# A change to a kernel

A Trainium2 kernel in Tile. Each change is traced through the code before it is run; then its result is given, and at the end why.

## The kernel

This version passes the check below.

~~~python
import math
from contextlib import ExitStack
import concourse.bass as bass
import concourse.tile as tile
from concourse import mybir
from concourse.masks import make_identity
from concourse._compat import with_exitstack
F32 = mybir.dt.float32
F16 = mybir.dt.float16
AF = mybir.ActivationFunctionType
OP = mybir.AluOpType
AX = mybir.AxisListType
P = 128
QR = 32
NQR = P // QR
NEG = 9000000000000000.0
EPS = 1e-5
EARLY = 3
@with_exitstack
def kernel_body(
    ctx: ExitStack,
    tc: tile.TileContext,
    x: bass.AP,
    adj: bass.AP,
    w_l0: bass.AP,
    e_l0: bass.AP,
    bias_l0: bass.AP,
    theta: bass.AP,
    bias_l1: bass.AP,
    psi_w: bass.AP,
    psi_b: bass.AP,
    phi1_w: bass.AP,
    phi1_b: bass.AP,
    phi2_w: bass.AP,
    phi2_b: bass.AP,
    q_w: bass.AP,
    k_w: bass.AP,
    v_w: bass.AP,
    out: bass.AP,
):
    nc = tc.nc
    B, N, D = x.shape
    NT = N // P
    NE = e_l0.shape[1]
    NK = NE // P
    NQ = B // 2
    const = ctx.enter_context(tc.tile_pool(name="const", bufs=1))
    xpool = ctx.enter_context(tc.tile_pool(name="xpool", bufs=NQ // 2))
    stats = ctx.enter_context(tc.tile_pool(name="stats", bufs=NQ + 2))
    psum = ctx.enter_context(tc.tile_pool(name="psum", bufs=8, space=bass.MemoryType.PSUM))
    work = ctx.enter_context(tc.tile_pool(name="work", bufs=4))
    bounce = ctx.enter_context(tc.tile_pool(name="bounce", bufs=4, space=bass.MemoryType.DRAM))
    def bank(name):
        return psum.tile([P, 512], F32, tag="bank", name=name)
    def tiles(ap):
        return ap.rearrange("p (t f) -> p t f", f=D)
    def blk(t):
        return slice(t * P, (t + 1) * P)
    def square_tile(name):
        return const.tile([P, NT, N], F32, tag="square", name=name, bufs=4)
    def crossed(ap):
        return ap.rearrange("p (a b c) -> p b a c", a=NT, b=NQR)
    def split(ap):
        return ap.rearrange("p (a b c) -> p a b c", a=NT, b=NQR)
    def load_crossed(dst, src):
        for b in range(NQR):
            nc.sync.dma_start(dst[:, b, :], src.rearrange("(a b c) w -> b a c w", a=NT, c=QR)[b])
    adj_s = square_tile("adj_s")
    adj_r = adj.rearrange("(t p) j -> p t j", p=P)
    for t in range(NT):
        nc.sync.dma_start(adj_s[:, t, :], adj_r[:, t, :])
    xt = []
    for q in range(NQ // 2):
        xt.append(xpool.tile([P, 2, NT, D], F32, tag="x", name=f"x_{q}"))
    def load_x(b):
        return nc.sync.dma_start(xt[b // 2][:, b % 2], x[b].rearrange("(t p) f -> p t f", p=P))
    def load_rows(ap, name):
        o = ap.shape[0] // P
        w = const.tile([P, o, ap.shape[1]], F32, name=name)
        nc.sync.dma_start(w, ap.rearrange("(o f) g -> f o g", f=P))
        return w
    def load_bcast(ap, name):
        w = const.tile([P, D], F32, name=name)
        nc.sync.dma_start(w, bass.AP(tensor=ap.tensor, offset=ap.offset, ap=[[0, P], [1, D]]))
        return w
    def spread(w, n):
        return w[:, None, :].to_broadcast([P, n, D])
    load_x(0)
    load_x(1)
    w0 = const.tile([P, 2, D], F32, name="w0")
    nc.sync.dma_start(w0, w_l0.rearrange("o f g -> f o g"))
    ecol = const.tile([P, NK], F32, name="ecol")
    nc.sync.dma_start(ecol, e_l0.rearrange("o (k p) -> p (o k)", p=P))
    elast = const.tile([P, 1], F32, name="elast")
    nc.sync.dma_start(elast, bass.AP(tensor=e_l0.tensor, offset=e_l0.offset + NE - 1, ap=[[0, P], [1, 1]]))
    for b in range(2, 8):
        load_x(b)
    b0 = load_bcast(bias_l0, "b0")
    qw = load_rows(q_w, "qw")[:, 0, :]
    kw = load_rows(k_w, "kw")[:, 0, :]
    for b in range(8, B // 2):
        load_x(b)
    th = load_rows(theta, "th")
    b1 = load_bcast(bias_l1, "b1")
    psi = load_rows(psi_w, "psi")[:, 0, :]
    psib = load_bcast(psi_b, "psib")
    phi1 = load_rows(phi1_w, "phi1")
    phi1b = const.tile([P, 1], F32, name="phi1b")
    nc.sync.dma_start(phi1b, phi1_b.rearrange("(p o) -> p o", o=1))
    phi2 = load_rows(phi2_w, "phi2")[:, 0, :]
    phi2b = load_bcast(phi2_b, "phi2b")
    vw = load_rows(v_w, "vw")[:, 0, :]
    prep_scope = ExitStack()
    prep = prep_scope.enter_context(tc.tile_pool(name="prep", bufs=1))
    by_source = tc.manual_schedule(engines={mybir.EngineType.PE, mybir.EngineType.DVE,
                                            mybir.EngineType.Activation, mybir.EngineType.Pool})
    by_source.__enter__()
    cols = prep.tile([P, N], F16, name="cols")
    nc.gpsimd.iota(cols, pattern=[[1, N]], base=0, channel_multiplier=0,
                   allow_small_or_imprecise_dtypes=True)
    rows = prep.tile([P, NT], F32, name="rows")
    nc.gpsimd.iota(rows, pattern=[[P, NT]], base=0, channel_multiplier=1,
                   allow_small_or_imprecise_dtypes=True)
    ident = const.tile([P, P], F32, name="ident")
    make_identity(nc, ident)
    identh = prep.tile([P, P], F16, name="identh")
    nc.gpsimd.tensor_copy(identh, ident)
    eps = const.tile([P, 1], F32, name="eps")
    nc.vector.memset(eps, EPS)
    nc.scalar.activation(prep.tile([P, 1], F32, name="roots"), eps, AF.Sqrt)
    zero = const.tile([P, 1], F32, name="zero")
    nc.vector.memset(zero, 0.0)
    ones = const.tile([P, P], F32, name="ones")
    nc.vector.memset(ones, 1.0)
    upto = prep.tile([P, NT, N], F16, name="upto")
    for t in range(NT):
        nc.vector.tensor_scalar(upto[:, t, :], cols, rows[:, t : t + 1], None, OP.is_ge)
    shift, scale = {}, {}
    def ln_stats(q, hold=False):
        st = stats.tile([P, NT, 2, 3], F32, tag="bn", name=f"bn_{q}", bufs=4)
        for k in range(NT):
            b, t = divmod(2 * k, NT)
            ins = nc.vector.bn_stats(st[:, k].rearrange("p e s -> p (e s)"),
                                     xt[q][:, b, t : t + 2, :].rearrange("p t f -> p f t"))
            if hold:
                tc.keep_in_program_order(ins)
        sd = stats.tile([P, NT, 2], F32, tag="sd", name=f"sd_{q}", bufs=4)
        nc.scalar.activation(sd, st[:, :, :, 2], AF.Sqrt, bias=eps, scale=1.0 / D)
        rs = stats.tile([P, NT, 2], F32, tag="rs", name=f"rs_{q}")
        nc.vector.reciprocal(rs, sd)
        sh = stats.tile([P, NT, 2], F32, tag="sh", name=f"sh_{q}")
        nc.vector.scalar_tensor_tensor(sh, st[:, :, :, 1], -1.0, rs, OP.mult, OP.mult)
        shift[q] = sh.rearrange("p k e -> p (k e)")
        scale[q] = rs.rearrange("p k e -> p (k e)")
    def normed(q, on_act=True):
        h = work.tile([P, 2, NT, D], F32, tag="h", name=f"h_{q}", bufs=3)
        for b in range(2):
            for t in range(NT):
                i = b * NT + t
                if on_act:
                    nc.scalar.activation(h[:, b, t, :], xt[q][:, b, t, :], AF.Relu,
                                         bias=shift[q][:, i : i + 1], scale=scale[q][:, i : i + 1])
                else:
                    nc.vector.tensor_scalar(h[:, b, t, :], xt[q][:, b, t, :], scale[q][:, i : i + 1],
                                            shift[q][:, i : i + 1], OP.mult, OP.add)
            if not on_act:
                nc.scalar.activation(h[:, b], h[:, b], AF.Relu)
        return h
    def feature_major(name):
        return work.tile([P, NQR, 2, P], F32, tag="hT", name=name, bufs=4)
    def transposed_by_pe(h, name):
        hT = feature_major(name)
        for b in range(2):
            p = bank(f"p_{name}_{b}")
            for t in range(NT):
                nc.tensor.transpose(p[:, blk(t)], h[:, b, t, :], ident)
            nc.scalar.copy(hT[:, :, b, :].rearrange("p b (a c) -> p b a c", c=QR), crossed(p))
        return hT
    def transposed(h, name):
        hb = late.tile([P, NQR, 2, NT, QR], F32, tag="hb", name=f"hb_{name}", bufs=2)
        for b in range(2):
            nc.vector.transpose(hb[:, :, b].rearrange("p j t r -> p t j r"),
                                h[:, b].rearrange("p t (j c) -> p t j c", c=QR))
        d = bounce.tile([NQR, QR, NQR, 2 * P], F32, tag="d", name=f"d_{name}")
        for i in range(NQR):
            nc.sync.dma_start(d[:, :, i, :].rearrange("j c e -> c j e"),
                              hb[i * QR : (i + 1) * QR].rearrange("c j b t r -> c j (b t r)"))
        hT = feature_major(name)
        nc.sync.dma_start(hT.rearrange("p i b n -> p (i b n)"), d.rearrange("j c i e -> (j c) (i e)"))
        return hT
    H = N // 2
    sums = {}
    def sum_steps(mat, name, eng=nc.gpsimd):
        a11, a12 = mat[:, 0:2, 0:H], mat[:, 2:4, 0:H]
        a21, a22 = mat[:, 0:2, H:N], mat[:, 2:4, H:N]
        extra = const.tile([P, 3, 2, H], F32, tag="sums", name=f"sums_{name}", bufs=3)
        s2, s3, s4 = extra[:, 0], extra[:, 1], extra[:, 2]
        sums[name] = {1: a11, 2: a12, 3: s4, 4: a22, 5: a21, 6: s2, 7: s3}
        for out, op, p, q in ((s3, OP.subtract, a11, a21), (a21, OP.add, a21, a22),
                              (s2, OP.subtract, a21, a11), (s4, OP.subtract, a12, s2)):
            tc.keep_in_program_order(eng.tensor_tensor(out, p, q, op))
            yield
    def right_blocks(half, name, engs):
        t = work.tile([P, 4, 2, D], F32, tag="rt", name=f"rt_{name}", bufs=2)
        b11, b12, b21, b22 = half(0, 0), half(0, 1), half(1, 0), half(1, 1)
        engs[0].tensor_sub(t[:, 0], b12, b11)
        engs[1].tensor_sub(t[:, 1], b22, t[:, 0])
        engs[2].tensor_sub(t[:, 2], b22, b12)
        engs[3].tensor_sub(t[:, 3], b21, t[:, 1])
        return {1: b11, 2: b21, 3: b22, 4: t[:, 3], 5: t[:, 0], 6: t[:, 1], 7: t[:, 2]}
    ORDER = ((1, "a", True), (6, "c", True), (5, "d", True), (7, "c", False), (2, "a", False),
             (4, "c", False), (3, "d", False))
    def products(name, form, left, right, evict):
        banks = {}
        for k, g, first in ORDER:
            if first:
                banks[g] = bank(f"p_{name}_{g}")
            form(banks[g], left[k], right[k], first)
            evict(k, banks[g])
            yield
    def by_feature(p, a, b, first):
        for k in range(2):
            nc.tensor.matmul(p[:, :H], b[:, k, :], a[:, k, :], start=(first and k == 0),
                             stop=(k == 1), skip_group_check=True)
    def by_token(p, a, b, first):
        for i in range(2):
            for k in range(2):
                nc.tensor.matmul(p[:, i * D : (i + 1) * D], a[:, k, blk(i)], b[:, k, :],
                                 start=(first and i == 0 and k == 0), stop=(k == 1),
                                 skip_group_check=True)
    def mixed(name, left, right, dst):
        m1 = work.tile([P, 3, H], F32, tag="u", name=f"u_{name}", bufs=2)
        def evict(k, p):
            p = p[:, :H]
            if k == 1:
                nc.scalar.copy(m1[:, 0], p)
            elif k == 6:
                nc.vector.tensor_add(m1[:, 1], p, m1[:, 0])
            elif k == 7:
                nc.vector.tensor_add(m1[:, 2], p, m1[:, 0])
            elif k == 5:
                return
            elif k == 2:
                nc.scalar.copy(dst[:, 0, :H], p)
            elif k == 4:
                nc.vector.tensor_add(dst[:, 0, H:], p, m1[:, 0])
            elif k == 3:
                nc.vector.tensor_add(dst[:, 1, :H], p, m1[:, 1])
        def evict2(k, p):
            evict(k, p)
            if k == 5:
                held.append(p)
            if k == 7:
                nc.vector.tensor_add(dst[:, 1, H:], held[0][:, :H], m1[:, 2])
        held = []
        return products(name, by_feature, left, right, evict2)
    def at(hT, b):
        return lambda t: hT[:, t, b, :]
    def columns(xT):
        return lambda t: xT[:, blk(t)]
    def projected(name, *terms):
        p = bank(name)
        for t in range(NT):
            for i, (hT, w) in enumerate(terms):
                nc.tensor.matmul(p[:, blk(t)], hT(t), w, start=(i == 0),
                                 stop=(i == len(terms) - 1))
        return tiles(p)
    def right_of(q):
        g = early[q][1]
        return right_blocks(lambda J, b: g[:, 2 * J : 2 * J + 2, b, :], f"g_{q}", [nc.gpsimd] * 4)
    def pair_tile(name):
        return work.tile([P, 2 * N + 2 * NT], F32, tag="pair", name=name, bufs=5)[:, : 2 * N]
    early = {}
    def layer0_first(q):
        ln_stats(q, hold=q in (2, 3, 4))
        yield
        h = normed(q)
        yield
        hT = (transposed_by_pe if q < EARLY else transposed)(h, f"hT0_{q}")
        yield
        if q >= EARLY:
            yield
        g = pair_tile(f"g_{q}").rearrange("p (t b f) -> p t b f", t=NT, b=2)
        for b in range(2):
            pg = projected(f"p_g_{q}_{b}", (at(hT, b), w0[:, 1, :]))
            nc.scalar.copy(g[:, :, b, :], pg)
        early[q] = hT, g
    def transpose_square(src, dst, name):
        for j in range(NT):
            p = bank(f"p_{name}_{j}")
            for i in range(NT):
                nc.tensor.transpose(p[:, blk(i)], src[:, i, blk(j)], ident)
            nc.scalar.copy(dst[:, j, :], p)
    adjT = prep.tile([P, NT, N], F32, name="adjT")
    cheb = square_tile("cheb")
    def cheb_rows(i):
        p = bank(f"p_cheb_{i}")
        for t in range(NT):
            nc.tensor.matmul(p, adjT[:, t, blk(i)], adj_s[:, t, :], start=(t == 0), stop=(t == NT - 1))
        nc.scalar.mul(cheb[:, i, :], p, 2.0)
        nc.gpsimd.tensor_sub(cheb[:, i, blk(i)], cheb[:, i, blk(i)], ident)
    first = {q: layer0_first(q) for q in range(NQ)}
    m = prep.tile([P, NT, N], F16, name="m")
    rc = prep.tile([P, NT], F32, name="rc")
    for t in range(NT):
        nc.vector.tensor_scalar(m[:, t, :], adj_s[:, t, :], 0.0, None, OP.is_gt, OP.add,
                                accum_out=rc[:, t : t + 1])
    rch = prep.tile([P, NT], F16, name="rch")
    nc.vector.tensor_copy(rch, rc)
    att = square_tile("att")
    for t in range(NT):
        nc.gpsimd.tensor_scalar(att[:, t, :], m[:, t, :], -1.0, -NEG, OP.add, OP.mult)
    pt = [bank(f"p_adjT_{j}") for j in range(NT)]
    for t in range(NT):
        for j in range(NT):
            nc.tensor.transpose(pt[j][:, blk(t)], adj_s[:, t, blk(j)], ident)
    for j in range(NT):
        nc.scalar.copy(adjT[:, j, :], pt[j])
    adjT_d = bounce.tile([N, N], F32, tag="adjT", name="adjT_d", bufs=1)
    nc.sync.dma_start(adjT_d.rearrange("(t p) w -> p t w", p=P), adjT)
    pi = bank("p_incl")
    for t in range(NT):
        for s in range(t + 1):
            nc.tensor.matmul(pi[:, t : t + 1], upto[:, s, blk(t)], rch[:, s : s + 1],
                             start=(s == 0), stop=(s == t))
    pc = bank("p_count")
    for t in range(NT):
        nc.tensor.matmul(pc, rch[:, t : t + 1].to_broadcast([P, P]), upto[:, t, :],
                         start=(t == 0), stop=(t == NT - 1))
    incl = prep.tile([P, NT], F32, name="incl")
    nc.vector.tensor_copy(incl, pi[:, :NT])
    before = prep.tile([P, NT], F32, name="before")
    nc.vector.tensor_sub(before, incl, rc)
    befh = prep.tile([P, NT], F16, name="befh")
    nc.vector.tensor_scalar(befh, before, float(NE), None, OP.min)
    cheb_rows(0)
    of_row = prep.tile([P, NT, NE], F16, name="of_row")
    pb = bank("p_before")
    pg = [bank(f"p_row_{kk}") for kk in range(NK)]
    for t in range(NT):
        s = prep.tile([P, NE], F16, tag="lt", name=f"lt_{t}", bufs=2)
        nc.vector.tensor_scalar(s, cols[:, :NE], incl[:, t : t + 1], None, OP.is_lt)
        nc.vector.scalar_tensor_tensor(of_row[:, t, :], cols[:, :NE], before[:, t : t + 1], s,
                                       OP.is_ge, OP.mult)
        for kk in range(NK):
            nc.tensor.matmul(pg[kk], of_row[:, t, blk(kk)], m[:, t, :], start=(t == 0), stop=(t == NT - 1))
    for kk in range(NK):
        for t in range(NT):
            nc.tensor.matmul(pb[:, kk : kk + 1], of_row[:, t, blk(kk)], befh[:, t : t + 1],
                             start=(t == 0), stop=(t == NT - 1))
    row_of = prep.tile([P, NK], F32, name="row_of")
    col_of = prep.tile([P, NK], F32, name="col_of")
    at_row = prep.tile([P, NK, N], F32, name="at_row")
    at_rowh = prep.tile([P, NK, N], F16, name="at_rowh")
    at_col = prep.tile([P, NK, N], F32, name="at_col")
    at_colh = prep.tile([P, NK, N], F16, name="at_colh")
    ecoln = prep.tile([P, NK], F32, name="ecoln")
    nc.vector.tensor_scalar(ecoln, ecol, -1.0, None, OP.mult)
    elastn = prep.tile([P, 1], F32, name="elastn")
    nc.vector.tensor_scalar(elastn, elast, -1.0, None, OP.mult)
    for kk in range(NK):
        s = prep.tile([P, N], F16, tag="scr", name=f"scr_r{kk}", bufs=2)
        nc.vector.tensor_scalar(s, pc, rows[:, kk : kk + 1], None, OP.is_le, OP.add,
                                accum_out=row_of[:, kk : kk + 1])
    bk = prep.tile([P, NK], F32, name="bk")
    nc.vector.tensor_copy(bk, pb[:, :NK])
    for kk in range(NK):
        w = prep.tile([P, N], F32, tag="scan", name=f"scan_{kk}", bufs=1)
        nc.vector.tensor_tensor_scan(w, pg[kk], zero.to_broadcast([P, N]), bk[:, kk : kk + 1], OP.add, OP.add)
        s = prep.tile([P, N], F16, tag="scr", name=f"scr_c{kk}", bufs=2)
        nc.vector.tensor_scalar(s, w, rows[:, kk : kk + 1], None, OP.is_le, OP.add,
                                accum_out=col_of[:, kk : kk + 1])
    for kk in range(NK):
        nc.vector.tensor_scalar(at_rowh[:, kk, :], cols, row_of[:, kk : kk + 1], None, OP.is_equal)
        nc.vector.tensor_scalar(at_colh[:, kk, :], cols, col_of[:, kk : kk + 1], -1.0, OP.is_equal, OP.mult)
    for kk in range(NK):
        nc.vector.tensor_scalar(at_row[:, kk, :], cols, row_of[:, kk : kk + 1], None, OP.is_equal)
        nc.vector.tensor_scalar(at_col[:, kk, :], cols, col_of[:, kk : kk + 1],
                                ecoln[:, kk : kk + 1], OP.is_equal, OP.mult)
    cheb_rows(1)
    next(first[0])
    next(first[0])
    diag = prep.tile([P, NT, P], F32, name="diag")
    least = prep.tile([P, NT], F32, name="least")
    total = prep.tile([P, NT], F32, name="total")
    scores = {}
    def score_rows(t):
        ph = bank(f"p_first_{t}")
        for kk in range(NK):
            nc.tensor.matmul(ph, at_rowh[:, kk, blk(t)], at_colh[:, kk, :], start=(kk == 0), stop=False)
        nc.tensor.matmul(ph, identh, m[:, t, :], start=False, stop=True)
        pv = bank(f"p_val_{t}")
        for kk in range(NK):
            nc.tensor.matmul(pv, at_row[:, kk, blk(t)], at_col[:, kk, :], start=(kk == 0), stop=(kk == NK - 1))
        scores[t] = ph, pv
    def softmax_rows(t):
        ph, pv = scores[t]
        u = prep.tile([P, N], F32, tag="u", name=f"u_{t}", bufs=2)
        nc.vector.scalar_tensor_tensor(u, ph, elastn, att[:, t, :], OP.mult, OP.add)
        nc.vector.tensor_add(u, pv, u)
        nc.vector.tensor_reduce(least[:, t : t + 1], u, axis=AX.X, op=OP.min)
        nc.scalar.activation(u, u, AF.Exp, bias=least[:, t : t + 1], scale=-1.0,
                             accum_out=total[:, t : t + 1])
        return u
    def scaled_rows(t, u):
        nc.vector.reciprocal(total[:, t : t + 1], total[:, t : t + 1])
        nc.scalar.mul(split(att[:, t, :]), crossed(u), total[:, t : t + 1])
        own = split(att[:, t, :])[:, :, t, :]
        d = diag[:, t, :].rearrange("p (b c) -> p b c", c=QR)
        nc.gpsimd.tensor_mul(d, own, ident.rearrange("p (b c) -> p b c", c=QR))
        nc.gpsimd.tensor_sub(own, own, d)
    score_rows(0)
    score_rows(1)
    u = softmax_rows(0)
    next(first[0])
    score_rows(2)
    for t in range(1, NT):
        un = softmax_rows(t)
        scaled_rows(t - 1, u)
        u = un
        if t == 1:
            score_rows(3)
            next(first[0], None)
            rights = {0: right_of(0)}
            cheb_rows(2)
    scaled_rows(NT - 1, u)
    attT = square_tile("attT")
    transpose_square(att, attT, "attT")
    cheb_rows(3)
    next(first[1])
    for _ in sum_steps(attT, "att", nc.vector):
        pass
    adiag = const.tile([P, N], F32, name="adiag")
    p = bank("p_adiag")
    for t in range(NT):
        nc.tensor.matmul(p[:, blk(t)], ones, diag[:, t, :], start=True, stop=True)
    nc.scalar.copy(adiag, p)
    next(first[1])
    by_source.__exit__(None, None, None)
    th12 = const.tile([P, 2, D], F32, name="th12")
    nc.gpsimd.tensor_add(th12, th[:, 1:3, :], th[:, 3:5, :])
    p = bank("p_qk_t")
    nc.tensor.transpose(p[:, blk(0)], qw, ident)
    nc.tensor.transpose(p[:, blk(1)], kw, ident)
    qkT = prep.tile([P, 2, D], F32, name="qkT")
    nc.scalar.copy(qkT, tiles(p)[:, :2, :])
    p = bank("p_qk")
    nc.tensor.matmul(p[:, :D], qkT[:, 0, :], qkT[:, 1, :], start=True, stop=True)
    qk = const.tile([P, D], F32, name="qk")
    nc.scalar.copy(qk, p[:, :D])
    prep_scope.close()
    late = ctx.enter_context(tc.tile_pool(name="late", bufs=4))
    for q in range(NQ // 2, NQ):
        xt.append(late.tile([P, 2, NT, D], F32, tag="x", name=f"x_{q}", bufs=NQ // 2))
    def straight(hT, b, scale, name):
        s = late.tile([P, N], F32, tag="hs", name=name, bufs=2)
        src = hT[:, :, b, :].rearrange("p b (a c) -> p a b c", c=QR)
        if scale is None:
            nc.gpsimd.tensor_copy(split(s), src)
        else:
            nc.gpsimd.tensor_mul(split(s), src, split(scale))
        return s
    def loads(q):
        for b in (2 * q, 2 * q + 1):
            tc.keep_in_program_order(load_x(b))
        yield
    def layer0(q):
        hT = early[q][0]
        hd = [straight(hT, b, adiag, f"hd_{q}_{b}") for b in range(2)]
        x11 = xt[q][:, 0, 0:2, :]
        nc.gpsimd.tensor_add(x11, x11, spread(b0, 2))
        right = rights.pop(q, None) or right_of(q)
        yield
        def x_of(I, b):
            return xt[q][:, b, 2 * I : 2 * I + 2, :]
        def diagonal(p, I, b, first):
            for i in range(2):
                nc.tensor.matmul(p[:, i * D : (i + 1) * D], hd[b][:, blk(2 * I + i)], w0[:, 0, :],
                                 start=(first and i == 0), stop=True, skip_group_check=True)
        u = work.tile([P, 3, 2, D], F32, tag="u", name=f"u_l0_{q}", bufs=2)
        held = {}
        def evict(k, p):
            pv = p[:, :H].rearrange("p (i f) -> p i f", i=2)
            if k == 1:
                nc.vector.tensor_add(u[:, 0], pv, spread(b0, 2))
                nc.gpsimd.tensor_add(x_of(1, 0), x_of(1, 0), u[:, 0])
            elif k == 6:
                nc.vector.tensor_add(u[:, 1], pv, u[:, 0])
                nc.gpsimd.tensor_add(x_of(0, 1), x_of(0, 1), u[:, 1])
            elif k == 5:
                held["d"] = pv
            elif k == 7:
                nc.vector.tensor_add(u[:, 2], pv, u[:, 0])
                nc.vector.tensor_add(u[:, 2], held["d"], u[:, 2])
                nc.gpsimd.tensor_add(x_of(1, 1), x_of(1, 1), u[:, 2])
            elif k == 2:
                diagonal(p, 0, 0, False)
                nc.vector.tensor_add(x_of(0, 0), pv, x_of(0, 0))
            elif k == 4:
                diagonal(p, 1, 0, False)
                nc.vector.tensor_add(x_of(1, 0), pv, x_of(1, 0))
            elif k == 3:
                diagonal(p, 0, 1, False)
                nc.vector.tensor_add(x_of(0, 1), pv, x_of(0, 1))
        for _ in products(f"l0_{q}", by_token, sums["att"], right, evict):
            pass
        p = bank(f"p_l0_{q}_e")
        diagonal(p, 1, 1, True)
        nc.vector.tensor_add(x_of(1, 1), p[:, :H].rearrange("p (i f) -> p i f", i=2), x_of(1, 1))
        ln_stats(q)
    def layer1(q):
        h = normed(q)
        yield
        hT = transposed(h, f"hT1_{q}")
        right = right_blocks(lambda J, b: h[:, b, 2 * J : 2 * J + 2, :], f"h_{q}", [nc.gpsimd] * 4)
        yield
        x1T = pair_tile(f"x1T_{q}").rearrange("p (b w) -> p b w", b=2)
        x2T = pair_tile(f"x2T_{q}").rearrange("p (b w) -> p b w", b=2)
        mixes = (mixed(f"x1T_{q}", sums["adj"], right, x1T), mixed(f"x2T_{q}", sums["cheb"], right, x2T))
        for _ in zip(*mixes):
            pass
        hs = [straight(hT, b, None, f"hs_{q}_{b}") for b in range(2)]
        yield
        for b in range(2):
            po = projected(f"p_l1_{q}_{b}", (columns(hs[b]), th[:, 0, :]), (columns(x1T[:, b]), th12[:, 0, :]),
                           (columns(x2T[:, b]), th12[:, 1, :]))
            y = late.tile([P, NT, D], F32, tag="y", name=f"y1_{q}_{b}", bufs=2)
            nc.vector.tensor_add(y, po, spread(b1, NT))
            nc.vector.scalar_tensor_tensor(xt[q][:, b], y, 0.0, xt[q][:, b], OP.max, OP.add)
        ln_stats(q)
    def layer2(q):
        h = normed(q)
        yield
        hT = transposed(h, f"hT2_{q}")
        yield
        yield
        feat = []
        for b in range(2):
            pf = projected(f"p_feat_{q}_{b}", (at(hT, b), psi))
            feat.append(late.tile([P, NT, D], F32, tag="y", name=f"feat_{q}_{b}", bufs=2))
            nc.vector.tensor_add(feat[b], pf, spread(psib, NT))
            nc.scalar.activation(feat[b], feat[b], AF.Relu)
        yield
        right = right_blocks(lambda J, b: feat[b][:, 2 * J : 2 * J + 2, :], f"feat_{q}", [nc.gpsimd] * 4)
        msgT = pair_tile(f"msgT_{q}").rearrange("p (b w) -> p b w", b=2)
        for _ in mixed(f"msgT_{q}", sums["sq"], right, msgT):
            pass
        nc.gpsimd.tensor_add(xt[q], xt[q], phi2b[:, None, None, :].to_broadcast([P, 2, NT, D]))
        yield
        h1T = pair_tile(f"h1T_{q}").rearrange("p (b w) -> p b w", b=2)
        for b in range(2):
            ph = bank(f"p_phi1_{q}_{b}")
            nc.tensor.matmul(ph, phi1[:, 1, :], hT[:, :, b, :], start=True, stop=False)
            nc.tensor.matmul(ph, phi1[:, 0, :], msgT[:, b], start=False, stop=True)
            nc.scalar.activation(crossed(h1T[:, b]), split(ph), AF.Relu, bias=phi1b)
        yield
        for b in range(2):
            po = projected(f"p_l2_{q}_{b}", (columns(h1T[:, b]), phi2))
            nc.vector.tensor_add(xt[q][:, b], po, xt[q][:, b])
        ln_stats(q)
    def layer3(q):
        h = normed(q, on_act=False)
        yield
        hT = transposed(h, f"hT3_{q}")
        yield
        yield
        for b in range(2):
            pp = bank(f"p_qkh_{q}_{b}")
            nc.tensor.matmul(pp, qk, hT[:, :, b, :], start=True, stop=True)
            both = work.tile([P, 2 * N + 2 * NT], F32, tag="pair", name=f"qkh_hv_{q}_{b}", bufs=5)
            qkh = both[:, :N]
            nc.vector.tensor_copy(crossed(qkh), split(pp))
            pv = projected(f"p_hv_{q}_{b}", (at(hT, b), vw))
            hv = both[:, N : N + NT * (D + 1)].rearrange("p (t f) -> p t f", f=D + 1)
            nc.gpsimd.memset(hv[:, :, D : D + 1], 1.0)
            nc.vector.tensor_copy(hv[:, :, :D], pv)
            yield
            ex = square_tile(f"ex_{q}_{b}")
            for t in range(NT):
                ps = bank(f"p_score_{q}_{b}_{t}")
                nc.tensor.matmul(ps, hT[:, t, b, :], qkh, start=True, stop=True)
                nc.scalar.activation(ex[:, t, :], ps, AF.Tanh, scale=1.0 / (8.0 * math.sqrt(D)))
            for t in range(NT):
                nc.scalar.activation(ex[:, t, :], ex[:, t, :], AF.Exp, scale=8.0)
                eng = nc.gpsimd if t % 2 else nc.vector
                eng.tensor_mul(ex[:, t, :], ex[:, t, :], adjTx[0][:, t, :])
            yield
            rsum = stats.tile([P, NT], F32, tag="rsum", name=f"rsum_{q}_{b}", bufs=4)
            for i0 in range(0, NT, 2):
                po = bank(f"p_av_{q}_{b}_{i0}").rearrange("p (i f) -> p i f", i=2)
                for i in range(2):
                    for t in range(NT):
                        nc.tensor.matmul(po[:, i, : D + 1], ex[:, t, blk(i0 + i)], hv[:, t, :],
                                         start=(t == 0), stop=(t == NT - 1))
                nc.vector.reciprocal(rsum[:, i0 : i0 + 2], po[:, :, D])
                for i in range(2):
                    xi = xt[q][:, b, i0 + i, :]
                    nc.vector.scalar_tensor_tensor(xi, po[:, i, :D], rsum[:, i0 + i : i0 + i + 1], xi,
                                                   OP.mult, OP.add)
            nc.sync.dma_start(out[2 * q + b].rearrange("(t p) f -> p t f", p=P), xt[q][:, b])
    adjTx = []
    def square():
        sq = square_tile("sq")
        load_crossed(sq, adj)
        adjTx.append(square_tile("adjTx"))
        load_crossed(adjTx[0], adjT_d)
        yield
        for i in range(NT):
            s = late.tile([P, N], F32, tag="hs", name=f"sq_{i}", bufs=2)
            nc.gpsimd.tensor_mul(split(s), crossed(sq[:, i, :]), crossed(sq[:, i, :]))
            nc.gpsimd.tensor_copy(sq[:, i, :], s)
        yield from sum_steps(sq, "sq")
    def late_sums():
        for name, mat in (("adj", adj_s), ("cheb", cheb)):
            yield from sum_steps(mat, name)
    next(first[2])
    next(first[3])
    waiting = [[layer0(q)] for q in range(NQ)]
    next(waiting[0][0])
    for q in range(NQ // 2, NQ):
        waiting[q - NQ // 2].append(loads(q))
    for q in range(1, NQ):
        waiting[max(q - 4, 0)].append(first[q])
    waiting[3].append(late_sums())
    waiting += [[layer1(q)] for q in range(NQ)]
    waiting[NQ + 6].append(square())
    for layer in (layer2, layer3):
        waiting += [[layer(q)] for q in range(NQ)]
    active = []
    while waiting or active:
        if waiting:
            active += waiting.pop(0)
        active = [g for g in active if next(g, active) is not active]
_INS = [
    "x", "adj", "L0_gnn_W", "L0_gnn_e", "L0_gnn_bias", "L1_gnn_Theta1", "L1_gnn_bias",
    "L2_gnn_psi_w", "L2_gnn_psi_b", "L2_gnn_phi1_w", "L2_gnn_phi1_b", "L2_gnn_phi2_w",
    "L2_gnn_phi2_b", "L3_gnn_q", "L3_gnn_k", "L3_gnn_v",
]
_OUTS = [((32, 512, 128), "float32")]
def kernel(**inputs):
    import numpy as _np
    import concourse.bacc as _bacc
    import concourse.tile as _tile
    from concourse import mybir as _mybir
    from concourse.bass_utils import run_bass_kernel_spmd as _run
    nc = _bacc.Bacc("TRN2", target_bir_lowering=False, num_devices=1)
    arrays, args = {}, []
    for name in _INS:
        a = _np.ascontiguousarray(inputs[name])
        arrays[f"in_{name}_dram"] = a
        args.append(nc.dram_tensor(f"in_{name}_dram", a.shape, _mybir.dt.from_np(a.dtype), kind="ExternalInput").ap())
    for i, (shape, dtype) in enumerate(_OUTS):
        dt = _mybir.dt.from_np(_np.dtype(dtype))
        args.append(nc.dram_tensor(f"out_{i}_dram", shape, dt, kind="ExternalOutput").ap())
    with _tile.TileContext(nc) as tc:
        kernel_body(tc, *args)
    r = _run(nc, [arrays], core_ids=[0])
    got = tuple(r.results[0][f"out_{i}_dram"] for i in range(len(_OUTS)))
    return got[0]
~~~

## The check

Each version is built for the chip and then run in the instruction-level simulator with its race detector on. The run must end, and the outputs must be finite and agree with the reference within bounds. A version can fail by a data race, a semaphore race, a deadlock, NaN or inf, wrong values, a read of memory that it has not written, or a refusal by the build. The simulator fills memory that was never written with NaN and refuses most reads of bytes that still belong to an earlier tile. Tile gives a tile its slot at its first write; tiles of one tag take their slots in the order in which the code first writes them, while other ready work may be reordered; a deadlock over slots is found when the kernel is built. The race detector takes semaphore waits and drains, with what follows from them, as order. Queue order serves between TensorE's matmuls and transposes, except in the row-tile case below; on another engine it does not order a compute instruction's write after an earlier compute instruction's read, whatever the distance. It also counts as data races, when nothing orders them, two engines on one PSUM bank and 32-partition quadrant, reads included; two matmuls from different row tiles of one tiling mode into one bank and quadrant; and two Pool instructions in which different Q7 cores both read or both write the same 16 partitions, the cores being counted from each operand's start partition. A wait on an engine's compute instruction covers its earlier compute instructions. Most reads of SBUF or PSUM bytes last written under another tensor's name are refused, padding included.

## Change 1, to the kernel above

~~~diff
--- before.py
+++ after.py
@@ -137,6 +137,9 @@
         nc.vector.tensor_scalar(upto[:, t, :], cols, rows[:, t : t + 1], None, OP.is_ge)
     shift, scale = {}, {}
     def ln_stats(q, hold=False):
+        for _ in stats_steps(q, hold):
+            pass
+    def stats_steps(q, hold=False):
         st = stats.tile([P, NT, 2, 3], F32, tag="bn", name=f"bn_{q}", bufs=4)
         for k in range(NT):
             b, t = divmod(2 * k, NT)
@@ -144,38 +147,53 @@
                                      xt[q][:, b, t : t + 2, :].rearrange("p t f -> p f t"))
             if hold:
                 tc.keep_in_program_order(ins)
+        yield
         sd = stats.tile([P, NT, 2], F32, tag="sd", name=f"sd_{q}", bufs=4)
         nc.scalar.activation(sd, st[:, :, :, 2], AF.Sqrt, bias=eps, scale=1.0 / D)
+        yield
         rs = stats.tile([P, NT, 2], F32, tag="rs", name=f"rs_{q}")
         nc.vector.reciprocal(rs, sd)
         sh = stats.tile([P, NT, 2], F32, tag="sh", name=f"sh_{q}")
         nc.vector.scalar_tensor_tensor(sh, st[:, :, :, 1], -1.0, rs, OP.mult, OP.mult)
         shift[q] = sh.rearrange("p k e -> p (k e)")
         scale[q] = rs.rearrange("p k e -> p (k e)")
-    def normed(q, on_act=True):
-        h = work.tile([P, 2, NT, D], F32, tag="h", name=f"h_{q}", bufs=3)
+    def normed_tile(q):
+        return work.tile([P, 2, NT, D], F32, tag="h", name=f"h_{q}", bufs=3)
+    def normed_steps(q, h):
         for b in range(2):
             for t in range(NT):
                 i = b * NT + t
-                if on_act:
-                    nc.scalar.activation(h[:, b, t, :], xt[q][:, b, t, :], AF.Relu,
-                                         bias=shift[q][:, i : i + 1], scale=scale[q][:, i : i + 1])
-                else:
-                    nc.vector.tensor_scalar(h[:, b, t, :], xt[q][:, b, t, :], scale[q][:, i : i + 1],
-                                            shift[q][:, i : i + 1], OP.mult, OP.add)
-            if not on_act:
-                nc.scalar.activation(h[:, b], h[:, b], AF.Relu)
+                nc.scalar.activation(h[:, b, t, :], xt[q][:, b, t, :], AF.Relu,
+                                     bias=shift[q][:, i : i + 1], scale=scale[q][:, i : i + 1])
+                yield
+    def normed(q, on_act=True):
+        h = normed_tile(q)
+        if on_act:
+            for _ in normed_steps(q, h):
+                pass
+            return h
+        for b in range(2):
+            for t in range(NT):
+                i = b * NT + t
+                nc.vector.tensor_scalar(h[:, b, t, :], xt[q][:, b, t, :], scale[q][:, i : i + 1],
+                                        shift[q][:, i : i + 1], OP.mult, OP.add)
+            nc.scalar.activation(h[:, b], h[:, b], AF.Relu)
         return h
     def feature_major(name):
         return work.tile([P, NQR, 2, P], F32, tag="hT", name=name, bufs=4)
     def transposed_by_pe(h, name):
         hT = feature_major(name)
-        for b in range(2):
-            p = bank(f"p_{name}_{b}")
+        for _ in pe_steps(h, name, hT):
+            pass
+        return hT
+    def pe_steps(h, name, hT):
+        ps = [bank(f"p_{name}_{b}") for b in range(2)]
+        for b in range(2):
             for t in range(NT):
-                nc.tensor.transpose(p[:, blk(t)], h[:, b, t, :], ident)
+                nc.tensor.transpose(ps[b][:, blk(t)], h[:, b, t, :], ident)
+        yield
+        for b, p in enumerate(ps):
             nc.scalar.copy(hT[:, :, b, :].rearrange("p b (a c) -> p b a c", c=QR), crossed(p))
-        return hT
     def transposed(h, name):
         hb = late.tile([P, NQR, 2, NT, QR], F32, tag="hb", name=f"hb_{name}", bufs=2)
         for b in range(2):
@@ -194,10 +212,10 @@
         a11, a12 = mat[:, 0:2, 0:H], mat[:, 2:4, 0:H]
         a21, a22 = mat[:, 0:2, H:N], mat[:, 2:4, H:N]
         extra = const.tile([P, 3, 2, H], F32, tag="sums", name=f"sums_{name}", bufs=3)
-        s2, s3, s4 = extra[:, 0], extra[:, 1], extra[:, 2]
-        sums[name] = {1: a11, 2: a12, 3: s4, 4: a22, 5: a21, 6: s2, 7: s3}
-        for out, op, p, q in ((s3, OP.subtract, a11, a21), (a21, OP.add, a21, a22),
-                              (s2, OP.subtract, a21, a11), (s4, OP.subtract, a12, s2)):
+        s1, s2, s4 = extra[:, 0], extra[:, 1], extra[:, 2]
+        sums[name] = {1: a11, 2: a12, 3: s4, 4: a22, 5: s1, 6: s2, 7: a21}
+        for out, op, p, q in ((s1, OP.add, a21, a22), (s2, OP.subtract, s1, a11),
+                              (a21, OP.subtract, a11, a21), (s4, OP.subtract, a12, s2)):
             tc.keep_in_program_order(eng.tensor_tensor(out, p, q, op))
             yield
     def right_blocks(half, name, engs):
@@ -272,34 +290,39 @@
         return work.tile([P, 2 * N + 2 * NT], F32, tag="pair", name=name, bufs=5)[:, : 2 * N]
     early = {}
     def layer0_first(q):
-        ln_stats(q, hold=q in (2, 3, 4))
-        yield
+        if q >= 4:
+            ln_stats(q)
+            yield
         h = normed(q)
         yield
         hT = (transposed_by_pe if q < EARLY else transposed)(h, f"hT0_{q}")
         yield
         if q >= EARLY:
             yield
+        for _ in project_steps(q, hT):
+            pass
+    def project_steps(q, hT):
         g = pair_tile(f"g_{q}").rearrange("p (t b f) -> p t b f", t=NT, b=2)
-        for b in range(2):
-            pg = projected(f"p_g_{q}_{b}", (at(hT, b), w0[:, 1, :]))
-            nc.scalar.copy(g[:, :, b, :], pg)
+        pg = [projected(f"p_g_{q}_{b}", (at(hT, b), w0[:, 1, :])) for b in range(2)]
+        yield
+        for b in range(2):
+            nc.scalar.copy(g[:, :, b, :], pg[b])
         early[q] = hT, g
-    def transpose_square(src, dst, name):
+    def transpose_rows(banks, src, t):
         for j in range(NT):
-            p = bank(f"p_{name}_{j}")
-            for i in range(NT):
-                nc.tensor.transpose(p[:, blk(i)], src[:, i, blk(j)], ident)
-            nc.scalar.copy(dst[:, j, :], p)
+            nc.tensor.transpose(banks[j][:, blk(t)], src[:, t, blk(j)], ident)
     adjT = prep.tile([P, NT, N], F32, name="adjT")
     cheb = square_tile("cheb")
     def cheb_rows(i):
         p = bank(f"p_cheb_{i}")
         for t in range(NT):
+            if t == 2:
+                yield
             nc.tensor.matmul(p, adjT[:, t, blk(i)], adj_s[:, t, :], start=(t == 0), stop=(t == NT - 1))
+        yield
         nc.scalar.mul(cheb[:, i, :], p, 2.0)
         nc.gpsimd.tensor_sub(cheb[:, i, blk(i)], cheb[:, i, blk(i)], ident)
-    first = {q: layer0_first(q) for q in range(NQ)}
+    first = {q: layer0_first(q) for q in range(2, NQ)}
     m = prep.tile([P, NT, N], F16, name="m")
     rc = prep.tile([P, NT], F32, name="rc")
     for t in range(NT):
@@ -312,8 +335,7 @@
         nc.gpsimd.tensor_scalar(att[:, t, :], m[:, t, :], -1.0, -NEG, OP.add, OP.mult)
     pt = [bank(f"p_adjT_{j}") for j in range(NT)]
     for t in range(NT):
-        for j in range(NT):
-            nc.tensor.transpose(pt[j][:, blk(t)], adj_s[:, t, blk(j)], ident)
+        transpose_rows(pt, adj_s, t)
     for j in range(NT):
         nc.scalar.copy(adjT[:, j, :], pt[j])
     adjT_d = bounce.tile([N, N], F32, tag="adjT", name="adjT_d", bufs=1)
@@ -333,7 +355,8 @@
     nc.vector.tensor_sub(before, incl, rc)
     befh = prep.tile([P, NT], F16, name="befh")
     nc.vector.tensor_scalar(befh, before, float(NE), None, OP.min)
-    cheb_rows(0)
+    pieces = [cheb_rows(i) for i in range(NT)]
+    next(pieces[0])
     of_row = prep.tile([P, NT, NE], F16, name="of_row")
     pb = bank("p_before")
     pg = [bank(f"p_row_{kk}") for kk in range(NK)]
@@ -348,6 +371,7 @@
         for t in range(NT):
             nc.tensor.matmul(pb[:, kk : kk + 1], of_row[:, t, blk(kk)], befh[:, t : t + 1],
                              start=(t == 0), stop=(t == NT - 1))
+    next(pieces[0])
     row_of = prep.tile([P, NK], F32, name="row_of")
     col_of = prep.tile([P, NK], F32, name="col_of")
     at_row = prep.tile([P, NK, N], F32, name="at_row")
@@ -362,6 +386,9 @@
         s = prep.tile([P, N], F16, tag="scr", name=f"scr_r{kk}", bufs=2)
         nc.vector.tensor_scalar(s, pc, rows[:, kk : kk + 1], None, OP.is_le, OP.add,
                                 accum_out=row_of[:, kk : kk + 1])
+    ln = [stats_steps(q) for q in range(4)]
+    next(ln[0])
+    next(ln[0])
     bk = prep.tile([P, NK], F32, name="bk")
     nc.vector.tensor_copy(bk, pb[:, :NK])
     for kk in range(NK):
@@ -370,6 +397,20 @@
         s = prep.tile([P, N], F16, tag="scr", name=f"scr_c{kk}", bufs=2)
         nc.vector.tensor_scalar(s, w, rows[:, kk : kk + 1], None, OP.is_le, OP.add,
                                 accum_out=col_of[:, kk : kk + 1])
+        next(ln[0], None)
+    h = {q: normed_tile(q) for q in range(2)}
+    hT = {q: feature_major(f"hT0_{q}") for q in range(2)}
+    normal = [normed_steps(q, h[q]) for q in range(2)]
+    turned = [pe_steps(h[q], f"hT0_{q}", hT[q]) for q in range(2)]
+    project = [project_steps(q, hT[q]) for q in range(2)]
+    next(pieces[0], None)
+    for _ in normal[0]:
+        pass
+    next(pieces[1])
+    next(pieces[1])
+    next(pieces[1], None)
+    next(turned[0])
+    next(turned[0], None)
     for kk in range(NK):
         nc.vector.tensor_scalar(at_rowh[:, kk, :], cols, row_of[:, kk : kk + 1], None, OP.is_equal)
         nc.vector.tensor_scalar(at_colh[:, kk, :], cols, col_of[:, kk : kk + 1], -1.0, OP.is_equal, OP.mult)
@@ -377,9 +418,9 @@
         nc.vector.tensor_scalar(at_row[:, kk, :], cols, row_of[:, kk : kk + 1], None, OP.is_equal)
         nc.vector.tensor_scalar(at_col[:, kk, :], cols, col_of[:, kk : kk + 1],
                                 ecoln[:, kk : kk + 1], OP.is_equal, OP.mult)
-    cheb_rows(1)
-    next(first[0])
-    next(first[0])
+    next(ln[1])
+    next(ln[1])
+    nc.scalar.activation(prep.tile([P, 1], F32, name="powers"), eps, AF.Exp)
     diag = prep.tile([P, NT, P], F32, name="diag")
     least = prep.tile([P, NT], F32, name="least")
     total = prep.tile([P, NT], F32, name="total")
@@ -395,7 +436,7 @@
         scores[t] = ph, pv
     def softmax_rows(t):
         ph, pv = scores[t]
-        u = prep.tile([P, N], F32, tag="u", name=f"u_{t}", bufs=2)
+        u = prep.tile([P, N], F32, tag="u", name=f"u_{t}", bufs=NT)
         nc.vector.scalar_tensor_tensor(u, ph, elastn, att[:, t, :], OP.mult, OP.add)
         nc.vector.tensor_add(u, pv, u)
         nc.vector.tensor_reduce(least[:, t : t + 1], u, axis=AX.X, op=OP.min)
@@ -409,25 +450,34 @@
         d = diag[:, t, :].rearrange("p (b c) -> p b c", c=QR)
         nc.gpsimd.tensor_mul(d, own, ident.rearrange("p (b c) -> p b c", c=QR))
         nc.gpsimd.tensor_sub(own, own, d)
-    score_rows(0)
-    score_rows(1)
-    u = softmax_rows(0)
-    next(first[0])
-    score_rows(2)
-    for t in range(1, NT):
-        un = softmax_rows(t)
-        scaled_rows(t - 1, u)
-        u = un
-        if t == 1:
-            score_rows(3)
-            next(first[0], None)
-            rights = {0: right_of(0)}
-            cheb_rows(2)
-    scaled_rows(NT - 1, u)
+    for t in range(NT):
+        score_rows(t)
+    next(project[0])
     attT = square_tile("attT")
-    transpose_square(att, attT, "attT")
-    cheb_rows(3)
-    next(first[1])
+    pt = [bank(f"p_attT_{j}") for j in range(NT)]
+    us = []
+    for t in range(NT):
+        if t == NT - 1:
+            next(project[0], None)
+        us.append(softmax_rows(t))
+        if t == 0:
+            next(ln[1], None)
+        else:
+            scaled_rows(t - 1, us[t - 1])
+        for _ in range(3):
+            next(normal[1], None)
+    scaled_rows(NT - 1, us[-1])
+    next(turned[1])
+    for t in range(NT):
+        transpose_rows(pt, att, t)
+    next(turned[1], None)
+    rights = {0: right_of(0)}
+    next(project[1])
+    for q in (2, 3):
+        next(ln[q])
+    for j in range(NT):
+        (nc.vector.tensor_copy if j % 2 else nc.scalar.copy)(attT[:, j, :], pt[j])
+    next(project[1], None)
     for _ in sum_steps(attT, "att", nc.vector):
         pass
     adiag = const.tile([P, N], F32, name="adiag")
@@ -435,7 +485,12 @@
     for t in range(NT):
         nc.tensor.matmul(p[:, blk(t)], ones, diag[:, t, :], start=True, stop=True)
     nc.scalar.copy(adiag, p)
-    next(first[1])
+    for q in (2, 3):
+        next(ln[q])
+        next(ln[q], None)
+    for i in (2, 3):
+        for _ in pieces[i]:
+            pass
     by_source.__exit__(None, None, None)
     th12 = const.tile([P, 2, D], F32, name="th12")
     nc.gpsimd.tensor_add(th12, th[:, 1:3, :], th[:, 3:5, :])
@@ -613,13 +668,11 @@
     def late_sums():
         for name, mat in (("adj", adj_s), ("cheb", cheb)):
             yield from sum_steps(mat, name)
-    next(first[2])
-    next(first[3])
     waiting = [[layer0(q)] for q in range(NQ)]
     next(waiting[0][0])
     for q in range(NQ // 2, NQ):
         waiting[q - NQ // 2].append(loads(q))
-    for q in range(1, NQ):
+    for q in range(2, NQ):
         waiting[max(q - 4, 0)].append(first[q])
     waiting[3].append(late_sums())
     waiting += [[layer1(q)] for q in range(NQ)]
~~~

### Trace

1. The hunks in order.
   - `ln_stats` becomes a wrapper over `stats_steps` with three parts (tags bn, sd, rs, sh).
   - `normed` is split into `normed_tile` and `normed_steps`. `pe_steps` takes two banks at once and copies later.
   - `sum_steps` reassigns s1, s3 and a21.
   - `layer0_first` drops statistics for q < 4, and `project_steps` is split out. `transpose_rows` goes row by row.
   - `cheb_rows` becomes a generator with two yields, driven through `pieces`.
   - The prologue is interleaved anew through `ln`, `normal`, `turned` and `project`. A `powers` activation is added, and prep tag u goes from 2 to NT slots.
   - All four `score_rows` now run first, and attT evacuation alternates ScalarE and VectorE.
   - `first[0]` and `first[1]` leave the later loop, and two `next(first[..])` calls go.

2. Constants: x is 32×512×128, so NT=4, NQ=16, H=256. NE is not printed; step 8 bounds NK.

3. Does `sum_steps` keep its algebra?
   - Before: s3=a11-a21, a21←a21+a22, s2=a21-a11, s4=a12-s2, with map 5:a21, 6:s2, 7:s3.
   - Now: s1=a21+a22, s2=s1-a11, then `(a21, OP.subtract, a11, a21)` stores s3 in a21, and s4=a12-s2. The map is 5:s1, 7:a21.
   - a21 is overwritten after its only other reader, s1. Product 5 gets a21+a22 and product 7 gets a11-a21, as before.
   - Shapes are [P,2,256] in both places. The in-place write has output equal to in1 elementwise, with no shift. The values agree.

4. Generator counts.
   - `stats_steps` has two yields. ln[0] gets next, next, then `next(ln[0], None)` inside the kk loop, so shift[0] exists before `normal[0]` runs.
   - ln[1] gets two calls, then `next(ln[1], None)` at t=0, ahead of the first `next(normal[1], None)`. ln[2] and ln[3] get one call before the attT copies, then two.
   - normal[1] holds 8 activations, and 4×3=12 calls cover them before `next(turned[1])`.
   - pieces[0] gets three calls: k-tiles 0 and 1, k-tiles 2 and 3, then the copy. pieces[1] gets three in a row, and 2 and 3 are drained by loops. All four rows of cheb are written.
   - turned and project get two calls each. `early[0]` is set at t=3, before `right_of(0)`. No call meets an unhandled StopIteration.

5. Can the eight banks deadlock?
   - At the row products the live banks are p_count, p_cheb_0, p_before and NK of p_row. That fits eight for NK=2. p_cheb_0 stays open alone in its bank, so no other start flag clears its bits.
   - Next come p_cheb_1 and two p_hT0_0 banks. Their ScalarE copies precede the exps in its order.
   - Four `score_rows` then take all eight banks. `next(project[0])` needs a ninth and tenth, so TensorE stalls there.
   - VectorE continues independently with softmax_rows(0), which needs only ph0, pv0, att and elastn, all earlier work. Its two reads free two banks, and project[0] starts.
   - Does ScalarE block this? Its order is sqrt(1), powers, exp(0), three normal[1] pieces, exp(1), mul(0), and so on. The project[0] copy comes only before exp(3). It waits on TensorE, which waits on VectorE's softmax_rows(0). No cycle.

6. The later banks.
   - turned[1] takes two, after softmax_rows(1). pt takes four, after softmax rows 2 and 3. project[1] takes the two that project[0]'s copies freed.
   - That is at most 4+2+2=8. p_adiag then takes a bank behind turned[1]'s copies, which precede project[1]'s matmuls through hT[1].
   - Is any of these needed by an instruction queued behind its own waiter? ScalarE's turned[1] copy follows mul(3), which needs VectorE's reciprocal(3), which needs exp(3). None of these needs a later TensorE instruction. It closes.

7. Values through the split transposes: `transpose_rows` writes `banks[j][:, blk(t)]` from `src[:, t, blk(j)]`, the same block map as the removed loop.
   - A transpose may clear written bits in the bank, but nothing accumulates there.
   - Copies for odd j read PSUM with one input on VectorE into SBUF, which is legal. Banks differ per j, and each copy depends on that bank's four transposes, so engine pairs on one bank stay ordered.

8. Space, since u grows by 4096 bytes, with 32-byte granules and NK=2.
   - Prep in bytes: cols 1024, identh 256, upto 4096, adjT 8192, m 4096, of_row 2048, lt 1024, at_row 4096, at_rowh 2048, at_col 4096, at_colh 2048, scr 2048, scan 2048, diag 2048, u 8192, qkT 1024 make 48384. Fifteen small tiles add 480, so 48864.
   - The late pool, opened after prep closes, needs hb 8192, x 32768, hs 4096, y 4096, which is 49152. So prep stays 288 bytes under a peak that the passing version already has.
   - With NK=3 the earlier prep would be about 52400. Const 65184, xpool 32768, stats 1792 and work 63648 make 163392, so 52400 more would exceed the about 208 KiB that the Trainium skill's SBUF page gives as usable. The passing version therefore implies NK≤2, and NK=1 is smaller. It fits.

9. Slots in the main loop.
   - Trip 0: first[2] and first[3] write h_2 and h_3, and first[4] does statistics. Work tag h has 3 slots, and h_0 and h_1 are spent.
   - Trip 1: hT0_2, hT0_3 and h_4. hT has four slots, and hT0_0 was read by layer0(0)'s `straight`.
   - Trip 2: first[2] projects, setting early[2] before layer0(2) starts later in the same trip. hT0_4 takes a free slot.
   - Trip 3: first[3] projects before layer0(3). Trip 4: first[4] projects before layer0(4). This is the former cadence, so no KeyError and no hT cycle.
   - bn has four slots. bn_4 waits for bn_0, whose readers finished in the prologue.

10. Remaining first reads.
   - Statistics of x_2 and x_3 read tiles loaded by `load_x(b)` for b=4..7, issued near the top.
   - `powers` reads eps, which is memset, and its output is unread. softmax u tiles are fully written by the first VectorE op.
   - pieces[2] and pieces[3] read adj_s and adjT before `late_sums` alters adj_s and before `prep_scope.close()`.
   - Dropping `hold` for q=4 removes only a scheduling pin; data dependencies remain.

11. Weighing: nothing found fails. The riskiest new access is project[0]'s ninth bank behind eight score banks, closed by softmax_rows(0) on VectorE needing only score 0. The prep growth comes second, closed by late's 49152 bytes. The forecast is a pass.

Verdict before the run: it passes the check (chance of passing: 88 in 100).

### Result

The version passed the check.

## Why change 1 passed

A near version produced NaN or inf:

~~~text
NonfiniteError: p_hT0_1_0_387 has 65536 nan elements, 100%
~~~

From that version to this one:

~~~diff
--- before.py
+++ after.py
@@ -454,5 +454,4 @@
         score_rows(t)
     next(project[0])
-    next(turned[1])
     attT = square_tile("attT")
     pt = [bank(f"p_attT_{j}") for j in range(NT)]
@@ -466,9 +465,10 @@
         else:
             scaled_rows(t - 1, us[t - 1])
-            transpose_rows(pt, att, t - 1)
         for _ in range(3):
             next(normal[1], None)
     scaled_rows(NT - 1, us[-1])
-    transpose_rows(pt, att, NT - 1)
+    next(turned[1])
+    for t in range(NT):
+        transpose_rows(pt, att, t)
     next(turned[1], None)
     rights = {0: right_of(0)}
~~~

The most breakable point is where `next(turned[1])` stands relative to the generator that fills `h[1]`. `pe_steps` transposes `h[:, b, t, :]` at its first `next`, and only `normed_steps(1, h[1])` writes that tile. It has eight pieces (2 × 4), drawn by `for _ in range(3): next(normal[1], None)` in a four-trip loop. Twelve calls exceed the eight needed, and the ninth exhausts the generator. `next(turned[1])` now follows the loop, so all eight activations are traced before the eight transposes. `next(ln[1], None)` at t=0 sets `shift[1]` and `scale[1]` before the first piece.

The near version called `next(turned[1])` right after `next(project[0])`, before any piece of `normal[1]`. The transposes read an `h_1` without a writer. The message names `p_hT0_1_0` with 65536 NaN elements, 128 × 512, the whole bank: all four blocks for b=0 came from unwritten memory.

The deciding rule comes from the code and the check's text: Tile orders a read only after writes already traced, and unwritten memory is NaN. The near version also interleaved `transpose_rows(pt, att, t - 1)`; the message does not touch that, and it was not run by itself.

On a chip. No chip run of this version is shown, and a pass in the simulator leaves that open.

The trace in hindsight. The forecast was right. Step 4 decided it: "12 calls cover them before `next(turned[1])`", with eight activations recounted. The weighing in step 11 ranked the project[0] bank wait higher, though the near run broke at the order step 4 closed.

One false statement, in step 1: "`first[0]` and `first[1]` leave the later loop". The old loop was `for q in range(1, NQ)`, so only `first[1]` leaves it; `first[0]` was never there. Nothing later used this.

The byte sums (48864, 49152, 163392) recount correctly. The result settles the doubts on bank deadlock and space.

To carry over. When straight code is split into generators and interleaved, count the `next` calls of the producer that are traced before the first `next` of its consumer, since a read traced before its tile's writes gets no dependency on them.
